# A change to a kernel

A Trainium2 kernel in raw Bass. Each change is traced through the code before it is run; then its result is given, and at the end why.

## The kernel

This version passes the check below. Parts that the changes do not touch are left out, as marked.

~~~python
from contextlib import ExitStack
import concourse.bass as bass
from concourse import mybir
ALU = mybir.AluOpType
ACT = mybir.ActivationFunctionType
AX = mybir.AxisListType
F32 = mybir.dt.float32
F16 = mybir.dt.float16
I32 = mybir.dt.int32
P = 128
DIM = 512
HEADS = 16
# ... lines 13 to 26 left out
EXPERTS = 8
TOPK = 2
FFN = 256
# ... lines 30 to 34 left out
TOKENS = 4096
SLOT_TILES = (TOKENS * TOPK // P + EXPERTS - 1 + 1) // 2 * 2
AHEAD = 4
class Ring:
    BANKS = 3
# ... lines 40 to 44 left out
    def at(cls, name, step):
# ... lines 46 to 50 left out
        q, par, last = step
        i = (cls.LAST if last else cls.STEP).index(name)
        bank = i % cls.BANKS
        here = (cls.LAST if last else cls.STEP)[:i]
# ... lines 55 to 57 left out
    def before(cls, name, step):
# ... lines 59 to 67 left out
        first = isinstance(step[0], int) and step[0] == 0 and step[1] == 0
        names = cls.FRONT if first else cls.STEP
        held = latest(names, len(names) - cls.BANKS + 1 + i % cls.BANKS)
        return held, 0 if held in cls.FRONT else -1
def build(nc, x, qkv_w, qkv_nw, proj_w, proj_nw, norm_w, s, w_gate, w_gu, w_dn, w_sgu, w_sdn, out):
    B, N, C = x.shape
    NCH = N // P
    QKV = qkv_w.shape[0]
    E = w_gate.shape[1]
    QT = QKV // P
    x_steps = x.rearrange("b (n p) c -> n p b c", p=P)
    x1_dram = nc.dram_tensor("x1_dram", [B * N, C], F32, kind="Internal").ap()
# ... lines 80 to 86 stand in the diff
    sgu = w_sgu.rearrange("(k p) (h g c) -> g h p k c", p=P, h=2, c=FFN)
    sdn = w_sdn.rearrange("(g f p) c -> g p f c", p=P, f=FT)
    setup_ctx = ExitStack()
    with ExitStack() as kept:
        def sb(ctx, name, shape, dt=F32):
            return ctx.enter_context(nc.sbuf_tensor(name, shape, dt))
        setup_sems = []
        def sem(ctx, name):
            s_ = ctx.enter_context(nc.semaphore(name))
            if ctx is setup_ctx:
                setup_sems.append(s_)
            return s_
        ident = sb(kept, "ident", [P, P])
        ones = sb(kept, "ones", [P, P])
        logits = sb(kept, "logits", [P, B, NCH, E])
        wmax = sb(kept, "wmax", [P, 4, NCH])
# ... lines 103 to 137 left out
        with setup_ctx as c:
# ... lines 139 to 200 left out
            def _(act):
                with nc.allow_non_contiguous_dma(reason="small vectors laid out as columns"):
                    act.dma_start(s_b[:], s.rearrange("(a h) -> a h", a=1).to_broadcast([P, HEADS])).then_inc(in_small, 16)
# ... lines 204 to 207 left out
                    for dst, src in ((qnw_b, qkv_nw), (nw_b, norm_w), (pnw_b, proj_nw)):
                        act.dma_start(dst[:], src.rearrange("(a h) -> a h", a=1).to_broadcast([P, DIM])).then_inc(in_small, 16)
# ... lines 210 to 230 left out
            def _(pool):
# ... lines 232 to 241 left out
                pool.affine_select(out=minus16[:], in_=minus16[:], compare_op=ALU.not_equal, fill=-1.0, base=0,
                                   pattern=[[-1, P]], channel_multiplier=1).then_inc(ident_ready, 1)
# ... lines 244 to 254 left out
            def _(v):
                steps = [0]
                def link(ins):
                    steps[0] += 1
                    ins.then_inc(dve, 1)
                    v.wait_ge(dve, steps[0])
# ... lines 261 to 288 left out
                v.tensor_reduce(gmax[:], wg[:], AX.XY, ALU.max, apply_absolute_value=True).then_inc(gmax_ready, 1)
# ... lines 290 to 315 left out
            def _(pe):
                pe.wait_ge(ident_ready, 1)
                pe.wait_ge(sums_ready, WPARTS)
                pe.matmul(tot[:], ones[:], asum[:], start=True, stop=True).then_inc(tot_ready, 1)
# ... lines 320 to 341 left out
def attention(nc, ctx, sb, sem, k):
# ... lines 343 to 346 left out
    x_steps, x1_steps, xn_steps, NCH, B = k["x_steps"], k["x1_steps"], k["xn_steps"], k["NCH"], k["B"]
    wmax, xT_dram = k["wmax"], k["xT_dram"]
# ... lines 349 to 355 left out
    with ExitStack() as c:
# ... lines 357 to 406 left out
        full = [sem(c, f"ring_full{i}") for i in range(Ring.BANKS)]
# ... lines 408 to 418 left out
        S = {n: sem(c, n) for n in names.split()}
# ... lines 420 to 434 left out
        READ = {"xnT": "xnT_ready", "rt": "logits_ready", "q": "q_ready", "k": "k_ready", "v": "v_ready",
                "kTr": "kS_ready", "kv": "kvm_ready", "ot": "oT_ready", "onT": "yl_ready", "proj": "x1_ready"}
# ... lines 437 to 447 left out
        def filled(eng, name, st):
            b, n = Ring.at(name, st)
            eng.wait_ge(full[b], n + 1)
            return ring[b]
        @block.sync
        def _(sp):
# ... lines 454 to 466 left out
            def load_weights(q, par):
                n = 2 * q + par
                for w, size, a in zip(flat, PART, START):
                    sp.dma_start(wraw[:, par, a:a + size], w[:, bass.ds(n * size, size)]).then_inc(wraw_in[par], 16)
# ... lines 471 to 502 left out
            for par in range(2):
                sp.wait_ge(xn_out[par], 16 * (NCH // 2))
                sp.wait_ge(x1_out[par], 16 * NCH)
                sp.wait_ge(xT_out[par], 16 * (NCH // 2))
# ... lines 507 to 778 left out
        def _(v):
# ... lines 780 to 782 left out
            def norm_stats(q, par):
# ... lines 784 to 790 left out
                v.tensor_scalar(ve[:, par], var, LN_EPS, None, ALU.add).then_inc(S["ve_ready"], 1)
# ... lines 792 to 796 left out
                v.tensor_scalar(hv2[:, par], hv[:, par], F32_EPS, None, ALU.add).then_inc(S["hv2_ready"], 1)
            def norm(q, par):
# ... lines 799 to 803 left out
                for u in range(B):
                    v.tensor_scalar(xn[:, par, u], xl[:, par, u], mv[:, par, u, 0:1], rstd[:, par, u:u + 1],
                                    ALU.subtract, ALU.mult).then_inc(S["xn_ready"], 1)
# ... lines 807 to 840 left out
            def weight_scales():
# ... lines 842 to 846 left out
                v.wait_ge(S["wmax_ready"], NCH)
                v.tensor_reduce(wtop[:], wmax[:], AX.X, ALU.max).then_inc(S["top_ready"], 1)
# ... lines 849 to 877 left out
            def masked_kv(u, q, par, st):
# ... lines 879 to 881 left out
                v.tensor_tensor(kvm[:, u], bank[:].rearrange("p (g e) -> p g e", g=KT),
                                bmask[:, None, :].to_broadcast([P, KT, P]), ALU.mult).then_inc(S["kvm_ready"], 1)
# ... lines 884 to 901 left out
            def second_norm(u, q, par):
# ... lines 903 to 906 left out
                v.tensor_scalar(z2[:, c1], ss2[:, c1], 1.0 / DIM, F32_EPS, ALU.mult, ALU.add).then_inc(S["z2_ready"], 1)
# ... lines 908 to 917 left out
            def residual(u, q, par, st):
# ... lines 919 to 924 left out
                v.scalar_tensor_tensor(out=x1[:, u], in0=bank[:], scalar=g2[:, c1], in1=xr[:, u],
                                       op0=ALU.mult, op1=ALU.add).then_inc(S["x1_ready"], 1)
# ... lines 927 to 982 left out
        def _(pool):
# ... lines 984 to 988 left out
            def decayed_q(q, par):
                n = 2 * q + par
                pool.wait_ge(S["q_ready"], 2 * n + 2)
                pool.tensor_tensor(qlam[:, par].rearrange("p g (u t) -> p g u t", u=B),
                                   qT[:, par].rearrange("p g (u t) -> p g u t", u=B),
                                   lamq[:, :, None, :].to_broadcast([P, KT, B, P]), ALU.mult
                                   ).then_inc(S["qlam_ready"], 1)
            def update(u, q, par):
                n = 2 * q + par
                pool.wait_ge(S["kvm_ready"], 2 * n + u + 1)
                pool.tensor_tensor(state[:, u], state[:, u], lamT[:, :, None].to_broadcast([P, KT, P]), ALU.mult
                                   ).then_inc(S["decayed"], 1)
                pool.wait_ge(S["decayed"], 2 * n + u + 1)
                pool.tensor_tensor(state[:, u], state[:, u], kvm[:, u], ALU.add).then_inc(state_ready[u], 1)
# ... lines 1003 to 1017 left out
                update(1, q, par)
            run_steps(pool, prologue, step)
            pool.wait_ge(S["top_ready"], 1)
# ... lines 1021 to 1028 stand in the diff
    TT = B * NCH
    UNITS = SLOT_TILES + AHEAD
    raw, raw_in = k["raw"], k["raw_in"]
    wscale, gate_inv, up_inv, out_inv = k["wscale"], k["gate_inv"], k["up_inv"], k["out_inv"]
# ... lines 1033 to 1035 left out
    with ExitStack() as c:
        WG = sb(c, "WG", [P, GROUPS + EXPERTS, KT, 2, 2 * FFN], F16)
        WD = sb(c, "WD", [P, GROUPS + EXPERTS, FT, 2, DIM], F16)
        posi = sb(c, "posi", [P, TOPK, TT], I32)
        slots = sb(c, "slots", [P, UNITS, 2], I32)
        unit_e = sb(c, "unit_e", [P, UNITS], I32)
# ... lines 1042 to 1044 left out
        idx = sb(c, "idx", [P, 2, 1], I32)
        xg = sb(c, "xg", [P, 2, DIM])
        idx_ready = sem(c, "idx_ready")
        xg_in = [sem(c, f"xg_in{i}") for i in range(2)]
        def index(v, q, par):
            r = 2 * q + par
            v.tensor_copy(idx[:, par], slots[:, bass.ds(r, 1), 0]).then_inc(idx_ready, 1)
        def gather(pool, q, par, passed):
            r = 2 * q + par
            wait_apart(pool, idx_ready, r + 1, passed)
            pool.indirect_dma_start(out=xg[:, par], out_offset=None, in_=xn_dram,
                                    in_offset=bass.IndirectOffsetOnAxis(ap=idx[:, par, 0:1], axis=0)
                                    ).then_inc(xg_in[par], 16)
        def at_step(a, n):
            return a[n] if isinstance(n, int) else a[bass.ds(n, 1)][0]
        def load_tokens(sp, half, par, n):
            sp.dma_start(xT[:, par], at_step(xT_dram, n)).then_inc(x_ins[half][par], 16)
            sp.dma_start(x1[:, par], at_step(x1_steps, n)).then_inc(x_ins[half][par], 16)
        def gate_up(pe, gu, x, w, tokens):
            for h in range(2):
                for f in range(FT):
                    a0 = h * FFN + f * P
                    for kk in range(KT):
                        for a, b in PASSES:
                            ins = pe.matmul(gu[:, h, f * tokens:(f + 1) * tokens],
                                            w[:, kk, b, a0:a0 + P],
                                            x[:, kk, a], start=(kk == 0 and (a, b) == PASSES[0]),
                                            stop=(kk == KT - 1 and (a, b) == PASSES[-1]))
            return ins
        def gate_up_rows(pe, gu, bank, x, w, parts):
            done = [(kk, a, b) for kk in range(KT) for a, b in PASSES]
            for i in parts:
                kk, a, b = done[i]
                ins = pe.matmul(gu[bank][:], x(kk, a), w[:, 0, kk, b, :],
                                start=(i == 0), stop=(i == len(done) - 1))
            return ins
        def down(pe, y, act_hl, w, first, last):
            for f in range(FT):
                for a, b in PASSES:
                    ins = pe.matmul(y[:], act_hl[a][:, f, :], w[:, f, b, :] if len(w.shape) == 4 else w[:, 0, f, b, :],
                                    start=(first and f == 0 and (a, b) == PASSES[0]),
# ... lines 1086 to 1091 stand in the diff
                sg = sb(c, f"sg_{half}", [P, FT, B * P])
                actv = sb(c, f"actv_{half}", [P, 2, FT, B * P])
                ah = sb(c, f"ah_{half}", [P, 2, FT, B * P], F16)
                al = sb(c, f"al_{half}", [P, 2, FT, B * P], F16)
                ys = sb(c, f"ys_{half}", [P, B, DIM])
                gu = [c.enter_context(nc.psum_tensor(f"gu{i}_{half}", [P, 2, FT * B * P], F32)) for i in range(2)]
                yp = [c.enter_context(nc.psum_tensor(f"yp{i}_{half}", [P, DIM], F32)) for i in range(2)]
                names = "gu_full act_ready sg_ready ah_ready al_ready y_full y_read sp_passed pool_passed"
                S = {x: sem(c, x) for x in names.split()}
                x_in = x_ins[half]
                y_out = [sem(c, f"y_out{i}") for i in range(B)]
                if half == 0:
                    high = sem(c, "high")
                    split = sem(c, "split")
                    room = WG[:, GROUPS + EXPERTS - 5:].rearrange("p g k s c -> p (g k s c)").bitcast(F32)
                    R, used_room = {}, 0
                    for x, shape in dict(
                            beats=[TT, EXPERTS, EXPERTS], ties=[TT, EXPERTS, EXPERTS], mx=[TT], shifted=[TT, EXPERTS],
                            pexp=[TT, EXPERTS], psum_=[TT], prec=[TT], prob=[TT, EXPERTS], rank=[TT, EXPERTS],
                            chosen=[TOPK, TT, EXPERTS], sel=[TT, EXPERTS], wsel=[TT, EXPERTS], wsum=[TT], wrecip=[TT],
# ... lines 1112 to 1118 stand in the diff
                        names_ = "abc"[:len(shape)]
                        flat_ = room[:, used_room:used_room + size]
                        R[x] = flat_ if len(shape) == 1 else flat_.rearrange(
                            f"p ({' '.join(names_)}) -> p {' '.join(names_)}", **dict(zip(names_[1:], shape[1:])))
                        used_room += size
                    over = room[:, 0:2 * TT * EXPERTS * EXPERTS]
                    R["picked"] = over[:, 0:TOPK * TT * EXPERTS].rearrange("p (k t e) -> p k t e", k=TOPK, t=TT)
                    R["pickedc"] = over[:, TOPK * TT * EXPERTS:2 * TOPK * TT * EXPERTS].rearrange(
# ... lines 1127 to 1134 stand in the diff
                    const_chain = sem(c, "const_chain")
                    shifted_ready = sem(c, "shifted_ready")
# ... lines 1137 to 1146 stand in the diff
                    gy = room[:, 0:2 * B * TOPK].rearrange("p (u i) c -> p u i c", u=B)
                    x1o = room[:, 2 * B * TOPK:2 * B * TOPK + 2 * B].rearrange("p (s u) c -> p s u c", s=2)
                    yo = xg
                    S |= {x: sem(c, x) for x in "gidx_ready ysum_ready own_ready oldsum_ready old_ready".split()}
# ... lines 1151 to 1153 left out
                def run_steps(eng, step):
                    step(0, 0, True, False)
                    step(0, 1, False, False)
                    with eng.Fori(1, HALF // 2 - 1) as q:
                        step(q, 0, False, False)
                        step(q, 1, False, False)
                    step(HALF // 2 - 1, 0, False, False)
                    step(HALF // 2 - 1, 1, False, True)
                def unit(q, par, g):
                    return GROUPS * (2 * q + par) + g
                def early(q, par):
                    return isinstance(q, int) and 2 * q + par < 2
                def pieces(g, late_only):
                    if late_only:
                        late = g - GROUPS // 2
                        return range(late * PIECES // 2, (late + 1) * PIECES // 2) if late >= 0 else ()
                    more = PIECES - GROUPS
                    return range(g + min(g, more), g + 1 + min(g + 1, more))
                block = c.enter_context(nc.Block())
                @block.sync
                def _(sp):
                    def load(q, par):
                        n = 2 * q + par
                        if half == 0 or not (isinstance(n, int) and n == 0):
                            load_tokens(sp, half, par, n + n0)
                        if half == 1:
                            sp.dma_start(x1o[:, par], at_step(x1_steps, n)).then_inc(xo_in[par], 16)
                    def raw_shared(g):
                        sp.wait_ge(split, PIECES * (g - 1))
                        load_group(sp, k, g)
                    def raw_routed(q, par):
                        e = 2 * q + par
                        wait_apart(sp, split, PIECES * (e + GROUPS - 1), S["sp_passed"])
# ... lines 1187 to 1190 left out
                    if half == 0:
                        for g in range(2, GROUPS):
                            raw_shared(g)
                    def step(q, par, first, last):
# ... lines 1195 to 1203 stand in the diff
                                sp.wait_ge(S["y_read"], B * n)
# ... lines 1205 to 1213 stand in the diff
                                dst = at_step(x1_steps, n + n0)
                            else:
                                sp.wait_ge(S["own_ready"], B * n + u + 1)
                                dst = at_step(out_steps, n + n0)
                            sp.dma_start(dst[:, u], ys[:, u]).then_inc(y_out[u], 16)
                            if half == 1:
# ... lines 1220 to 1227 stand in the diff
                            sp.wait_ge(yo_out[u], 16 * HALF)
                @block.tensor
                def _(pe):
                    if half == 0:
                        pe.wait_ge(split, PIECES)
                    pe.wait_ge(x_in[0], 32)
                    gate_up(pe, gu[0], xT[:, 0], WG[:, 0], B * P).then_inc(S["gu_full"], 1)
                    def step(q, par, first, last):
                        n = 2 * q + par
                        for g in range(GROUPS):
                            i = unit(q, par, g)
                            if not (last and g == GROUPS - 1):
                                g1 = (g + 1) % GROUPS
# ... lines 1241 to 1243 left out
                                elif half == 0 and first:
                                    pe.wait_ge(split, PIECES * (g1 + 1))
                                if not (first and g == 0):
                                    pe.wait_ge(S["act_ready"], i)
                                gate_up(pe, gu[g1 % 2], xT[:, p1], WG[:, g1], B * P).then_inc(S["gu_full"], 1)
                            pe.wait_ge(S["al_ready"], i + 1)
                            for u in range(B):
                                if g == 0 and not first:
                                    pe.wait_ge(S["y_read"], B * (n - 1) + u + 1)
                                rows = slice(u * P, (u + 1) * P)
                                ins = down(pe, yp[u], (ah[:, g % 2, :, rows], al[:, g % 2, :, rows]), WD[:, g],
                                           g == 0, g == GROUPS - 1)
                                if g == GROUPS - 1:
                                    ins.then_inc(S["y_full"], 1)
                            if half == 0 and isinstance(i, int) and i == GROUPS:
                                pe.wait_ge(sel_ready, 1)
                                pe.wait_ge(const_ready, 1)
# ... lines 1261 to 1266 stand in the diff
                    def high_part(place, b, i, gu_scale, dn_scale):
                        dst = WG[:, place, i, 0, :] if i < KT else WD[:, place, i - KT, 0, :]
                        act.activation(dst, raw[:, b, i], ACT.Copy, scale=gu_scale if i < KT else dn_scale).then_inc(high, 1)
# ... lines 1270 to 1272 left out
                            high_part(g, g % 2, i, wscale[:, 2:3], wscale[:, 3:4])
                    def high_routed(q, par, i):
                        e = 2 * q + par
                        place = e + GROUPS
# ... lines 1277 to 1282 stand in the diff
                        act.activation(dst, raw[:, par:par + 1, i], ACT.Copy,
                                       scale=wscale[:, 0:1] if i < KT else wscale[:, 1:2]).then_inc(high, 1)
                    if half == 0:
                        high_group(0)
# ... lines 1287 to 1289 left out
                    def step(q, par, first, last):
                        for g in range(GROUPS):
                            i = unit(q, par, g)
# ... lines 1293 to 1297 left out
                            if half == 0:
                                if first and g < GROUPS - 2:
# ... lines 1300 to 1304 left out
                def _(v):
                    steps = [0]
                    def link(ins):
                        steps[0] += 1
                        ins.then_inc(rc, 1)
                        v.wait_ge(rc, steps[0])
                    def low_part(place, b, i, gu_scale, dn_scale):
                        w = WG[:, place, i] if i < KT else WD[:, place, i - KT]
                        v.scalar_tensor_tensor(out=w[:, 1, :], in0=raw[:, b, i], scalar=gu_scale if i < KT else dn_scale,
                                               in1=w[:, 0, :], op0=ALU.mult, op1=ALU.subtract).then_inc(split, 1)
# ... lines 1315 to 1318 left out
                    def low_routed(q, par, i):
                        e = 2 * q + par
                        v.wait_ge(high, PIECES * (e + GROUPS) + i + 1)
# ... lines 1322 to 1326 left out
                        v.scalar_tensor_tensor(out=w[:, 0, 1, :], in0=raw[:, par, i],
                                               scalar=wscale[:, 0:1] if i < KT else wscale[:, 1:2],
                                               in1=w[:, 0, 0, :], op0=ALU.mult, op1=ALU.subtract).then_inc(split, 1)
# ... lines 1330 to 1337 left out
                    def compare():
                        of, by = R["prob"][:, :, :, None], R["prob"][:, :, None, :]
                        v.wait_ge(const_ready, 1)
# ... lines 1341 to 1345 left out
                    def ranks():
# ... lines 1347 to 1349 left out
                        v.tensor_scalar(R["sel"], R["rank"], float(TOPK), None, ALU.is_lt).then_inc(sel_ready, 1)
                        v.wait_ge(sel_ready, 1)
                    def combine_weights():
                        link(v.tensor_tensor(R["wsel"], R["sel"], R["prob"], ALU.mult))
                        link(v.tensor_reduce(R["wsum"], R["wsel"], AX.X, ALU.add))
                        link(v.reciprocal(R["wrecip"], R["wsum"]))
                        link(v.tensor_tensor(R["comb"], R["wsel"], R["wrecip"][:, :, None].to_broadcast([P, TT, EXPERTS]),
                                             ALU.mult))
                    def positions():
                        v.wait_ge(counts_ready, 1)
                        link(v.tensor_copy(R["tots"], rp[:, 1, :].rearrange("p (t e) -> p t e", e=EXPERTS)))
                        a, b, d = R["tots"], R["cumA"], 1
                        while d < TT:
                            v.tensor_copy(b[:, 0:d], a[:, 0:d])
                            link(v.tensor_tensor(b[:, d:], a[:, d:], a[:, 0:TT - d], ALU.add))
                            a, b, d = b, (R["cumB"] if b is R["cumA"] else R["cumA"]), 2 * d
                        v_counts = a[:, TT - 1]
                        link(v.tensor_tensor(R["used"], v_counts[:, :, None].to_broadcast([P, EXPERTS, TT]),
                                             R["steps128"][:, None, :].to_broadcast([P, EXPERTS, TT]), ALU.is_gt))
                        link(v.tensor_reduce(R["tiles"], R["used"], AX.X, ALU.add))
                        link(v.tensor_tensor(R["before"], R["lower"],
                                             R["tiles"][:, None, :].to_broadcast([P, EXPERTS, EXPERTS]), ALU.mult))
                        link(v.tensor_reduce(R["base"], R["before"], AX.X, ALU.add))
                        v.tensor_tensor(R["ends"], R["base"], R["tiles"], ALU.add)
                        link(v.tensor_tensor(R["pos"], a[:], R["tots"], ALU.subtract))
                        link(v.tensor_tensor(R["pos"], R["pos"], rp[:, 0, :].rearrange("p (t e) -> p t e", e=EXPERTS),
                                             ALU.add))
                        link(v.tensor_scalar(R["base"], R["base"], float(P), None, ALU.mult))
                        link(v.tensor_tensor(R["pos"], R["pos"], R["base"][:, None, :].to_broadcast([P, TT, EXPERTS]),
                                             ALU.add))
                    def send():
# ... lines 1381 to 1395 stand in the diff
                                        ).then_inc(shifted_ready, 1)
                        low_group(0)
                        low_group(1)
                    def token_outputs(q, par):
                        n = 2 * q + par
                        for u in range(B):
# ... lines 1402 to 1404 left out
                            v.scalar_tensor_tensor(out=ys[:, u], in0=yp[u][:], scalar=out_inv[:, 1:2], in1=x1[:, par, u],
                                                   op0=ALU.mult, op1=ALU.add).then_inc(S["y_read"], 1)
                        if half == 1:
                            for u in range(B):
                                v.wait_ge(S["y_read"], B * n + u + 1)
                                v.wait_ge(gy_in[u], 64 * (n + 1))
                                v.tensor_tensor(ys[:, u], ys[:, u], gy[:, u, 0], ALU.add).then_inc(S["ysum_ready"], 1)
                                v.wait_ge(S["ysum_ready"], B * n + u + 1)
                                v.tensor_tensor(ys[:, u], ys[:, u], gy[:, u, 1], ALU.add).then_inc(S["own_ready"], 1)
                    def gather_places(q, par, u):
                        n = 2 * q + par
                        v.wait_ge(gy_in[u], 64 * n)
                        for i, m in enumerate((n + n0, n)):
                            col = posi[:].rearrange("p k (u n) -> p k u n", u=B)[:, :, u, bass.ds(m, 1)]
                            ins = v.tensor_copy(gidx[:, u, TOPK * i:TOPK * (i + 1)], col[:, :, 0])
                        ins.then_inc(S["gidx_ready"], 1)
                    def step(q, par, first, last):
# ... lines 1422 to 1424 left out
                        for g in range(GROUPS):
                            i = unit(q, par, g)
# ... lines 1427 to 1432 left out
                            v.tensor_tensor(al[:, g % 2], actv[:, g % 2], ah[:, g % 2], ALU.subtract
                                            ).then_inc(S["al_ready"], 1)
                            if g == 0 and not first:
                                token_outputs(*((q, 0) if par == 1 else (q - 1, 1)))
                            if half == 0:
                                if first and g < GROUPS - 2:
                                    low_group(g + 2)
                                for piece in pieces(g, early(q, par)):
                                    low_routed(q, par, piece)
# ... lines 1442 to 1449 stand in the diff
                            token_outputs(q, par)
                    run_steps(v, step)
                @block.gpsimd
# ... lines 1453 to 1460 stand in the diff
                        pool.affine_select(out=R["lower"], in_=R["lower"], compare_op=ALU.is_gt, fill=0.0, base=0,
# ... lines 1462 to 1478 stand in the diff
                    def step(q, par, first, last):
                        n = 2 * q + par
                        for u in range(B):
                            if not first:
# ... lines 1483 to 1485 left out
                            for i in range(2 * TOPK):
                                pool.indirect_dma_start(
                                    out=gy[:, u, i], out_offset=None, in_=y_dram,
                                    in_offset=bass.IndirectOffsetOnAxis(ap=gidx[:, u, i:i + 1], axis=0)).then_inc(gy_in[u], 16)
                        for u in range(B):
# ... lines 1491 to 1493 left out
                            pool.tensor_tensor(yo[:, u], x1o[:, par, u], gy[:, u, 2], ALU.add).then_inc(S["oldsum_ready"], 1)
                            pool.wait_ge(S["oldsum_ready"], B * n + u + 1)
                            pool.tensor_tensor(yo[:, u], yo[:, u], gy[:, u, 3], ALU.add).then_inc(S["old_ready"], 1)
                    run_steps(pool, step)
        def routed():
            with ExitStack() as c:
# ... lines 1500 to 1506 left out
                gu = [c.enter_context(nc.psum_tensor(f"rgu{i}", [P, 2 * FFN], F32)) for i in range(2)]
# ... lines 1508 to 1511 left out
                S = {x: sem(c, "r_" + x) for x in names.split()}
# ... lines 1513 to 1521 left out
                def _(sp):
# ... lines 1523 to 1530 left out
                    for par in range(2):
                        sp.wait_ge(y_out[par], 16 * (SLOT_TILES // 2))
                @block.gpsimd
                def _(pool):
# ... lines 1535 to 1541 left out
                    for par in range(2):
                        pool.wait_ge(xg_in[par], 16 * (SLOT_TILES // 2 + 2))
                @block.tensor
                def _(pe):
# ... lines 1546 to 1559 left out
                    gate_up_rows(pe, gu, 0, xs(0), WG[:, place(0)], range(3 * KT)).then_inc(S["gu_full"], 1)
                    def tile(q, par, first, places):
# ... lines 1562 to 1572 left out
                        gate_up_rows(pe, gu, 1 - par, xs(1 - par), WG[:, nxt], REST).then_inc(S["gu_full"], 1)
# ... lines 1574 to 1580 left out
                    def some(h, first):
# ... lines 1582 to 1613 left out
                def _(v):
# ... lines 1615 to 1618 left out
                    def x_low(q, par):
                        r = 2 * q + par
                        v.wait_ge(S["xh_ready"], r + 1)
                        v.scalar_tensor_tensor(out=xh[:, par, 1], in0=xt[:], scalar=X_SCALE, in1=xh[:, par, 0],
                                               op0=ALU.mult, op1=ALU.subtract).then_inc(S["xl_ready"], 1)
# ... lines 1624 to 1629 left out
                    def step(q, par, first):
# ... lines 1631 to 1636 left out
                        v.tensor_tensor(al[:, par], at[par][:], ah[:, par], ALU.subtract).then_inc(S["al_ready"], 1)
# ... lines 1638 to 1664 left out
~~~

## The check

Each version is built for the chip and then run in the instruction-level simulator with its race detector on. The run must end, and the outputs must be finite and agree with the reference within bounds. A version can fail by a data race, a semaphore race, a deadlock, NaN or inf, wrong values, a read of memory that it has not written, or a refusal by the build. The simulator fills memory that was never written with NaN and refuses most reads of bytes that still belong to an earlier tile. The race detector takes semaphore waits and drains, with what follows from them, as order. Queue order serves between TensorE's matmuls and transposes, except in the row-tile case below; on another engine it does not order a compute instruction's write after an earlier compute instruction's read, whatever the distance. It also counts as data races, when nothing orders them, two engines on one PSUM bank and 32-partition quadrant, reads included; two matmuls from different row tiles of one tiling mode into one bank and quadrant; and two Pool instructions in which different Q7 cores both read or both write the same 16 partitions, the cores being counted from each operand's start partition. A wait on an engine's compute instruction covers its earlier compute instructions. Most reads of SBUF or PSUM bytes last written under another tensor's name are refused, padding included.

## Change 1, to the kernel above

~~~diff
--- before.py
+++ after.py
@@ -80,7 +80,6 @@
     xn_dram = nc.dram_tensor("xn_dram", [B * N, C], F32, kind="Internal").ap()
     xT_dram = nc.dram_tensor("xT_dram", [NCH, P, KT, 2, B * P], F16, kind="Internal").ap()
     y_dram = nc.dram_tensor("y_dram", [SLOT_TILES * P, C], F32, kind="Internal").ap()
-    slot_dram = nc.dram_tensor("slot_dram", [(SLOT_TILES + AHEAD) * P, 2], I32, kind="Internal").ap()
     out_steps = out.rearrange("b (n p) c -> n p b c", p=P)
     x1_steps = x1_dram.rearrange("(b n p) c -> n p b c", b=B, p=P)
     xn_steps = xn_dram.rearrange("(b n p) c -> n p b c", b=B, p=P)
@@ -1021,8 +1020,8 @@
             pool.partition_all_reduce(wall[:], wtop[:], P, R_MAX).then_inc(S["all_ready"], 1)
 def experts(nc, sb, sem, k):
     ident, ones, logits, wmax = k["ident"], k["ones"], k["logits"], k["wmax"]
-    x1_steps, out_steps, xT_dram, xn_dram, y_dram, slot_dram = (
-        k[x] for x in "x1_steps out_steps xT_dram xn_dram y_dram slot_dram".split())
+    x1_steps, out_steps, xT_dram, xn_dram, y_dram = (
+        k[x] for x in "x1_steps out_steps xT_dram xn_dram y_dram".split())
     w_gu, w_dn, w_sgu, w_sdn, NCH, B = (k[x] for x in "w_gu w_dn w_sgu w_sdn NCH B".split())
     GROUPS = w_sdn.shape[0] // FFN
     HALF = NCH // 2
@@ -1086,6 +1085,7 @@
                                     stop=(last and f == FT - 1 and (a, b) == PASSES[-1]))
             return ins
         FIRST, REST = range(0, 6), range(6, 3 * KT)
+        PAIRS = TOPK * TT // (GROUPS * (HALF - 4))
         def shared(half):
             n0 = half * HALF
             with ExitStack() as c:
@@ -1112,7 +1112,7 @@
                             comb=[TT, EXPERTS], cumA=[TT, EXPERTS], cumB=[TT, EXPERTS], tots=[TT, EXPERTS],
                             used=[EXPERTS, TT], tiles=[EXPERTS], lower=[EXPERTS, EXPERTS], before=[EXPERTS, EXPERTS],
                             base=[EXPERTS], ends=[EXPERTS], pos=[TT, EXPERTS], posk=[TOPK, TT], unitf=[UNITS],
-                            steps128=[TT], unit_no=[UNITS], earlier=[P]).items():
+                            steps128=[TT], earlier=[P]).items():
                         size = 1
                         for d in shape:
                             size *= d
@@ -1127,8 +1127,18 @@
                         "p (k t e) -> p k t e", k=TOPK, t=TT)
                     R["passed"] = over[:, 2 * TOPK * TT * EXPERTS:2 * TOPK * TT * EXPERTS + UNITS * EXPERTS].rearrange(
                         "p (n e) -> p n e", e=EXPERTS)
-                    payload = sb(c, f"payload_{half}", [P, TOPK, TT, 2], I32)
-                    blank = sb(c, f"blank_{half}", [P, UNITS * 2], I32)
+                    tokens = sb(c, f"tokens_{half}", [P, TOPK * TT])
+                    weights = sb(c, f"weights_{half}", [P, TOPK * TT])
+                    rowi = sb(c, f"rowi_{half}", [P, TOPK * TT], I32)
+                    rowf = sb(c, f"rowf_{half}", [P, TOPK * TT])
+                    tilef = sb(c, f"tilef_{half}", [P, TOPK * TT])
+                    row_no = sb(c, f"row_no_{half}", [P, P])
+                    unit_no = sb(c, f"unit_no_{half}", [P, UNITS])
+                    late = WG[:, GROUPS + EXPERTS - 2:].rearrange("p g k s c -> p (g k s c)").bitcast(F32)
+                    at_row = xg[:].rearrange("p b (m r) -> p b m r", m=PAIRS)
+                    at_unit = late[:, 0:2 * PAIRS * UNITS].rearrange("p (b m n) -> p b m n", b=2, m=PAIRS)
+                    sent = late[:, 2 * PAIRS * UNITS:6 * PAIRS * UNITS].rearrange("p (b m v n) -> p b m v n", b=2, m=PAIRS, v=2)
+                    slot_ps = c.enter_context(nc.psum_tensor("slot_ps", [P, 2, UNITS], F32))
                     rp = c.enter_context(nc.psum_tensor("rp", [P, 2, TT * EXPERTS], F32))
                     rc = sem(c, "routing_chain")
                     const_ready = sem(c, "const_ready")
@@ -1137,10 +1147,14 @@
                     pexp_ready = sem(c, "pexp_ready")
                     sel_ready = sem(c, "sel_ready")
                     counts_ready = sem(c, "counts_ready")
-                    payload_ready = sem(c, "payload_ready")
-                    blank_out = sem(c, "blank_out")
-                    slot_out = sem(c, "slot_out")
-                    slot_in = sem(c, "slot_in")
+                    row_ready = sem(c, "row_ready")
+                    tile_ready = sem(c, "tile_ready")
+                    unit_ready = sem(c, "unit_ready")
+                    sent_ready = sem(c, "sent_ready")
+                    sent_used = sem(c, "sent_used")
+                    slots_ready = sem(c, "slots_ready")
+                    zero_ready = sem(c, "zero_ready")
+                    units_ready = sem(c, "units_ready")
                 else:
                     gidx = sb(c, f"gidx_{half}", [P, B, 2 * TOPK], I32)
                     room = raw[:].rearrange("p b i c -> p (b i) c")
@@ -1195,9 +1209,6 @@
                         n = 2 * q + par
                         if half == 0:
                             raw_routed(q, par)
-                            if last:
-                                sp.wait_ge(slot_out, 16 * TOPK * TT)
-                                sp.dma_start(slots[:], slot_dram.rearrange("(a p) b -> p a b", p=P)).then_inc(slot_in, 16)
                         if not last:
                             q1, p1 = (q, 1) if par == 0 else (q + 1, 0)
                             if not first:
@@ -1205,9 +1216,6 @@
                                 if half == 1:
                                     sp.wait_ge(S["old_ready"], B * n)
                             load(q1, p1)
-                        if first and half == 0:
-                            sp.wait_ge(const_ready, 1)
-                            sp.dma_start(slot_dram.rearrange("(p a) b -> p (a b)", p=P), blank[:]).then_inc(blank_out, 16)
                         for u in range(B):
                             if half == 0:
                                 sp.wait_ge(S["y_read"], B * n + u + 1)
@@ -1220,8 +1228,6 @@
                                 sp.wait_ge(S["old_ready"], B * n + u + 1)
                                 sp.dma_start(at_step(out_steps, n)[:, u], yo[:, u]).then_inc(yo_out[u], 16)
                     run_steps(sp, step)
-                    if half == 0:
-                        sp.wait_ge(slot_in, 16)
                     for u in range(B):
                         sp.wait_ge(y_out[u], 16 * HALF)
                         if half == 1:
@@ -1261,6 +1267,19 @@
                                 flat = R["sel"].rearrange("p t e -> p (t e)")
                                 pe.matmul(rp[:, 0, :], R["earlier"], flat, start=True, stop=True)
                                 pe.matmul(rp[:, 1, :], ones[:], flat, start=True, stop=True).then_inc(counts_ready, 1)
+                            if half == 0 and isinstance(i, int) and i == 2 * GROUPS - 1:
+                                pe.wait_ge(zero_ready, 1)
+                                pe.matmul(slot_ps[:].rearrange("p b n -> p (b n)"), ones[:],
+                                          sent[:, 0, 0].rearrange("p b n -> p (b n)"), start=True, stop=False,
+                                          skip_group_check=True).then_inc(sent_used, 1)
+                            if half == 0 and not isinstance(i, int):
+                                c_ = unit(q, par, g) - 2 * GROUPS
+                                pe.wait_ge(sent_ready, c_ + 1)
+                                for m in range(PAIRS):
+                                    ins = pe.matmul(slot_ps[:].rearrange("p b n -> p (b n)"), at_row[:, g % 2, m],
+                                                    sent[:, g % 2, m].rearrange("p b n -> p (b n)"), start=False, stop=False,
+                                                    skip_group_check=True)
+                                ins.then_inc(sent_used, 1)
                     run_steps(pe, step)
                 @block.scalar
                 def _(act):
@@ -1277,6 +1296,8 @@
                         if i == 0:
                             act.wait_ge(raw_in[par], 48 * (q + 1 + GROUPS // 2))
                         if isinstance(e, int):
+                            if e == EXPERTS - 2 and i == 0:
+                                act.wait_ge(sent_used, TOPK * TT // PAIRS + 1)
                             high_part(place, par, i, wscale[:, 0:1], wscale[:, 1:2])
                             return
                         dst = WG[:, bass.ds(place, 1), i, 0, :] if i < KT else WD[:, bass.ds(place, 1), i - KT, 0, :]
@@ -1381,15 +1402,34 @@
                         whole = [P, TOPK, TT, EXPERTS]
                         v.tensor_tensor(R["picked"], R["chosen"], R["pos"][:, None].to_broadcast(whole), ALU.mult)
                         link(v.tensor_tensor(R["pickedc"], R["chosen"], R["comb"][:, None].to_broadcast(whole), ALU.mult))
-                        v.tensor_reduce(payload[:].bitcast(F32)[:, :, :, 1], R["pickedc"], AX.X, ALU.add)
+                        v.tensor_reduce(weights[:].rearrange("p (k t) -> p k t", k=TOPK), R["pickedc"], AX.X, ALU.add)
                         link(v.tensor_reduce(R["posk"], R["picked"], AX.X, ALU.add))
-                        v.tensor_copy(posi[:], R["posk"]).then_inc(payload_ready, 1)
+                        link(v.tensor_copy(posi[:], R["posk"]))
+                        link(v.tensor_single_scalar(rowi[:], posi[:].rearrange("p k t -> p (k t)"), P - 1,
+                                                    ALU.bitwise_and))
+                        v.tensor_copy(rowf[:], rowi[:]).then_inc(row_ready, 1)
+                        v.wait_ge(row_ready, 1)
+                        link(v.tensor_tensor(tilef[:], R["posk"].rearrange("p k t -> p (k t)"), rowf[:], ALU.subtract))
+                        v.tensor_scalar(tilef[:], tilef[:], 1.0 / P, None, ALU.mult).then_inc(tile_ready, 1)
+                    def place_pairs(q, par, g):
+                        chunk = GROUPS * (2 * (q - 1) + par) + g
+                        some, b = bass.ds(PAIRS * chunk, PAIRS), g % 2
+                        if g == 0 and par == 0:
+                            v.wait_ge(sent_used, chunk + 1)
+                        else:
+                            v.wait_ge(sent_used, chunk)
+                        v.tensor_tensor(at_row[:, b], row_no[:, None, :].to_broadcast([P, PAIRS, P]),
+                                        rowf[:, some][:, :, None].to_broadcast([P, PAIRS, P]), ALU.is_equal)
+                        v.tensor_tensor(at_unit[:, b], unit_no[:, None, :].to_broadcast([P, PAIRS, UNITS]),
+                                        tilef[:, some][:, :, None].to_broadcast([P, PAIRS, UNITS]), ALU.is_equal
+                                        ).then_inc(unit_ready, 1)
                     def unit_experts():
                         full = [P, UNITS, EXPERTS]
                         link(v.tensor_tensor(R["passed"], R["ends"][:, None, :].to_broadcast(full),
-                                             R["unit_no"][:, :, None].to_broadcast(full), ALU.is_le))
+                                             unit_no[:, :, None].to_broadcast(full), ALU.is_le))
                         link(v.tensor_reduce(R["unitf"], R["passed"], AX.X, ALU.add))
-                        v.tensor_scalar(unit_e[:], R["unitf"], float(EXPERTS - 1), float(GROUPS), ALU.min, ALU.add)
+                        v.tensor_scalar(unit_e[:], R["unitf"], float(EXPERTS - 1), float(GROUPS), ALU.min, ALU.add
+                                        ).then_inc(units_ready, 1)
                     if half == 0:
                         link(v.tensor_reduce(R["mx"], lg, AX.X, ALU.max))
                         v.tensor_tensor(R["shifted"], lg, R["mx"][:, :, None].to_broadcast([P, TT, EXPERTS]), ALU.subtract
@@ -1442,8 +1482,13 @@
                             if half == 0 and isinstance(i, int) and i < 2 * GROUPS:
                                 (probabilities, compare, compare_equal, ranks, combine_weights, positions, send,
                                  unit_experts)[i]()
+                            if half == 0 and not isinstance(i, int):
+                                place_pairs(q, par, g)
                             if half == 0 and last and g == 1:
-                                v.wait_ge(slot_in, 16)
+                                v.wait_ge(sent_used, TOPK * TT // PAIRS + 1)
+                                v.tensor_copy(slots[:].bitcast(F32)[:, :, 1], slot_ps[:, 1])
+                                v.tensor_copy(slots[:, :, 0], slot_ps[:, 0]).then_inc(slots_ready, 1)
+                                v.wait_ge(slots_ready, 1)
                                 index(v, 0, 0)
                                 index(v, 0, 1)
                         if last:
@@ -1453,8 +1498,7 @@
                 def _(pool):
                     if half == 0:
                         pool.memset(R["earlier"], 1.0)
-                        pool.memset(R["lower"], 1.0)
-                        pool.memset(blank[:], 0).then_inc(const_chain, 1)
+                        pool.memset(R["lower"], 1.0).then_inc(const_chain, 1)
                         pool.wait_ge(const_chain, 1)
                         pool.affine_select(out=R["earlier"], in_=R["earlier"], compare_op=ALU.is_gt, fill=0.0, base=0,
                                            pattern=[[1, P]], channel_multiplier=-1)
@@ -1462,17 +1506,28 @@
                                            pattern=[[1, EXPERTS], [-1, EXPERTS]], channel_multiplier=0)
                         pool.iota(R["steps128"], [[P, TT]], base=0, channel_multiplier=0,
                                   allow_small_or_imprecise_dtypes=True)
-                        pool.iota(R["unit_no"], [[1, UNITS]], base=0, channel_multiplier=0,
+                        pool.iota(unit_no[:], [[1, UNITS]], base=0, channel_multiplier=0,
                                   allow_small_or_imprecise_dtypes=True)
-                        pool.iota(payload[:, :, :, 0], [[0, TOPK], [NCH * P, B], [P, NCH]], base=0, channel_multiplier=1
-                                  ).then_inc(const_ready, 1)
-                        pool.wait_ge(payload_ready, 1)
-                        pool.wait_ge(blank_out, 16)
-                        for kk in range(TOPK):
-                            for t in range(TT):
-                                pool.indirect_dma_start(
-                                    out=slot_dram, out_offset=bass.IndirectOffsetOnAxis(ap=posi[:, kk, t:t + 1], axis=0),
-                                    in_=payload[:, kk, t, :], in_offset=None).then_inc(slot_out, 16)
+                        pool.iota(row_no[:], [[1, P]], base=0, channel_multiplier=0,
+                                  allow_small_or_imprecise_dtypes=True)
+                        pool.iota(tokens[:], [[0, TOPK], [NCH * P, B], [P, NCH]], base=0, channel_multiplier=1,
+                                  allow_small_or_imprecise_dtypes=True).then_inc(const_ready, 1)
+                        pool.wait_ge(units_ready, 1)
+                        pool.memset(sent[:, 0, 0], 0.0).then_inc(zero_ready, 1)
+                        def place_pairs(q, par, g):
+                            chunk = GROUPS * (2 * (q - 1) + par) + g
+                            some, b = bass.ds(PAIRS * chunk, PAIRS), g % 2
+                            wide = [P, PAIRS, UNITS]
+                            pool.wait_ge(unit_ready, chunk + 1)
+                            pool.tensor_tensor(sent[:, b, :, 0], at_unit[:, b],
+                                               tokens[:, some][:, :, None].to_broadcast(wide), ALU.mult)
+                            pool.tensor_tensor(sent[:, b, :, 1], at_unit[:, b],
+                                               weights[:, some][:, :, None].to_broadcast(wide), ALU.mult
+                                               ).then_inc(sent_ready, 1)
+                        with pool.Fori(1, HALF // 2 - 1) as q:
+                            for par in range(2):
+                                for g in range(GROUPS):
+                                    place_pairs(q, par, g)
                         for par in range(2):
                             gather(pool, 0, par, S["pool_passed"])
                         return
~~~

### Trace

1. Hunks in order.
 - `slot_dram` goes, in the build and in `experts`.
 - `PAIRS` is new.
 - `unit_no` leaves the `R` carve.
 - `payload` and `blank` go. `tokens`, `weights`, `rowi`, `rowf`, `tilef`, `row_no` and `unit_no` come as SBUF tensors, `late`/`at_unit`/`sent` as views of `WG`, `at_row` as a view of `xg`, and `slot_ps` in PSUM.
 - Semaphores `payload_ready`, `blank_out`, `slot_out`, `slot_in` are swapped for eight new ones.
 - SP loses the blank store, the slot load and the waits.
 - PE gains a zeroing matmul and PAIRS matmuls per unit.
 - ACT gains a wait at expert 6.
 - DVE gains `place_pairs`, a longer `send`, and the `slots` copy.
 - Pool loses the scatters and gains iotas, a memset and products.

2. Constants. `yp` has two entries indexed by `u in range(B)`, so B = 2. TT = 4096/128 = 32, NCH = 16, HALF = 8. Eight functions are indexed by `i < 2 * GROUPS`, so GROUPS = 4. PAIRS = 64/(4·4) = 4. SLOT_TILES = (64+8)//2*2 = 72, UNITS = 76. `Fori(1, HALF // 2 - 1)` runs q = 1, 2, so n = 2..5 with 4 groups: 16 chunks of 4 pairs = 64. All pairs are covered, and the last slice is 60..63.

3. Do the views fit? `xg` is [P,2,512], split as 4×128: exact. `late` is places 10 and 11, 4096 F32. `at_unit` takes 0..608 and `sent` 608..1824. That stays inside place 10 (2048 F32).

4. What else lives there? `room` starts at place 7, so place 10 is room offset 6144. Adding the carve: beats and ties reach 4096, `chosen` ends at 5728, `sel` 5984, `wsel` 6240, `comb` 6560, `cumA` 6816, `cumB` 7072, `pos` 7992, `posk` 8056, `unitf` 8132, `steps128` 8164, `earlier` 8292. `late` use spans 6144..7968, so it overlays `wsel` through `pos`. Is each dead by then? Pool's memset of `sent[:, 0, 0]` follows `pool.wait_ge(units_ready, 1)`, an increment on the last instruction of `unit_experts`, after every reader of those arrays. DVE's first `at_unit` write waits `sent_used` 1, which follows `zero_ready`, hence `units_ready`. PE's operands `sel` and `earlier` lie outside. No overlap is live.

5. Buffer turns. `sent_used` is 1 after the zero matmul and j+2 after chunk j. Chunk 0 (q=1, par 0, g 0) waits 1. Chunk 1 uses b = 1 and waits 1. Chunk 2 reuses b = 0 and waits 2, chunk 0 done. Chunk 8 waits 9, chunk 7 done, stronger than needed. Chunk 15 waits 15, chunk 13 done. Pool writes `sent` only after `unit_ready` chunk+1, behind DVE's wait, so PE's earlier reads are ordered too. `unit_ready` sits on the later of two DVE instructions and covers `at_row`; PE gets it through `sent_ready`. Every reuse carries a semaphore chain.

6. Expert weights overwriting `late`. Step n writes place n+4; steps 2..5 reach places 6..9, room offsets below 6144. Step 6 writes place 10, and `e == EXPERTS - 2 and i == 0` is met at g = 0, whose pieces are range(0, 2). It waits 64/4+1 = 17, the total of `sent_used`. At 17 PE has read `sent`, and Pool had read `at_unit` before that. Place 11 is not used by the views. Closed by that wait.

7. Does PE stall in a cycle? At i = 7 PE waits `zero_ready`, needing DVE's eighth function. DVE there needs `gu_full` 8 (issued earlier), ACT's high pieces, and raw expert 1 from SP. SP's step 1 needs y_read 2, given by `token_outputs` at DVE i = 4, and split 24, given by the shared groups. PE is not in that loop. In the middle (n = 4, g = 0), DVE's wait for 9 needs PE's chunk 7, which needs DVE's chunk 7 and Pool; PE put out the `gu_full` and `y_full` that DVE takes first before chunk 7. ACT's wait for 17 needs chunk 15 at step 5, before ACT's step 6 work is wanted. No cycle.

8. DVE `send`. `posi`, `rowi` are linked; `rowf` is waited by `row_ready`; the `tilef` difference is linked. The final `tilef` scale has no DVE wait on `tile_ready`. Is it read unordered by `place_pairs`? `unit_experts` then runs `link`, whose wait is on a later DVE instruction and covers it. `weights` is covered by the next link, and Pool sees it through `units_ready`. `bitwise_and` acts on int32 in and out, which the Trainium skill calls exact in raw-bit mode.

9. Pool. `tokens`, `row_no`, `unit_no` precede `const_ready`, which `compare` waits. Pool's own later read of `tokens` follows `units_ready`, downstream of that. The iota pattern 2·2·16 = 64 matches (k, b, n), the flat order of `posi`. All Pool operands start at partition 0, so cores keep their own partitions. Pool touches no PSUM.

10. Values. Output row r, column (v, n) sums over p of `at_row[p, r]` times `sent[p, v, n]`: token and weight at row r of tile n. Each slot gets at most one nonzero term, and unfilled ones 0, as the blank store gave. Token numbers are at most 4095; fp32 operands hold them. Position/128 is exact. The zeroing matmul has `start=True` on all 128 partitions and 152 columns, so later `start=False` adds. DVE reads `slot_ps` after 17, with no later PE write.

11. PSUM space. `gu` 2×4096 bytes, `yp` 2×2048, `rp` 2048, `slot_ps` 608: eight banks if each tensor takes whole banks. Does `slot_ps`, allocated before `rp`, push `rp` across a bank? That depends on the allocator's padding, which no printed line shows; with padding exactly 8 banks are filled.

12. SBUF. WG 98304, WD 49152, `raw` 24576 (inferred), `posi`/`slots`/`unit_e`/`idx` 1176, `xg` 4096, `xT` and `x1` 8192 each, `sg` 2048, `actv` 4096, `ah`, `al` 2048 each, `ys` 4096: 208024. `ident`, `ones`, `logits`, `wmax` add 2304: 210328. New buffers are 5·256 + 512 + 304 = 2096: 212424, against about 208 KiB usable by the skill. Hidden kept tensors have about 400 bytes left. The printed ones (`wscale`, three inverses) are tens of bytes. Close, but not shown to overflow.

13. Tail. `gather` into `xg` waits `idx_ready`, after DVE's wait for 17, so `at_row` reads are over. `slots` is copied, `slots_ready` waited, then indexed. No remaining wait names a removed semaphore.

14. Weighing. No ordering or value fault is found. What remains is the build: about 400 bytes of SBUF slack and a full PSUM. The riskiest new access is `at_unit`/`sent` inside WG place 10, closed by `act.wait_ge(sent_used, TOPK * TT // PAIRS + 1)` and by `units_ready`. The forecast is a pass, with a build refusal next in likelihood.

Verdict before the run: it passes the check (chance of passing: 75 in 100).

### Result

The version passed the check. It also gave the right result on a Trainium2 chip.

## Why change 1 passed

A near version failed with a data race:

~~~text
RaceCondition: Single-core race (core 0)
WRITE(WG) without proper synchronization with prior op READ(WG) which is Pool instruction #193, but this WRITE is only synchronized with Pool instructions through #191.
Prior Instruction I-6856 :  PL TensorTensor out=[dt.float32@WG_set+21772:[[24576, 128], [152, 4], [1, 76]]] in=[dt.float32@WG_set+20784:[[24576, 128], [1, 304]], dt.float32@weights_0_set:R[Pool_tmp_6857][[64, 128], [1, 4], [0, 76]]] op=AluOpType.mult  update:S[sent_ready]++1
[cut]
~~~

From that version to this one:

~~~diff
--- before.py
+++ after.py
@@ -1297,4 +1297,6 @@
                             act.wait_ge(raw_in[par], 48 * (q + 1 + GROUPS // 2))
                         if isinstance(e, int):
+                            if e == EXPERTS - 2 and i == 0:
+                                act.wait_ge(sent_used, TOPK * TT // PAIRS + 1)
                             high_part(place, par, i, wscale[:, 0:1], wscale[:, 1:2])
                             return
~~~

The easiest place to break is the reuse of WG. `late = WG[:, GROUPS + EXPERTS - 2:]` puts `at_unit` and `sent` in place 10, where expert 6's weights go later. The line that keeps it right is `act.wait_ge(sent_used, TOPK * TT // PAIRS + 1)` under `if e == EXPERTS - 2 and i == 0`: 64/4 + 1 = 17, the whole count, zeroing matmul included. PE's last increment follows its wait for the 16th `sent_ready`, which sits on Pool's second product, so 17 covers Pool's reads and PE's.

The near version lacks just those two lines. In the message the input starts at element 20784. Place 10 starts at 10·2048 = 20480, and `at_unit` buffer 1 lies 304 further. The output 21772 = 20480 + 608 + 608 + 76 is `sent` buffer 1, value 1. So the read is the weights product of an odd chunk, likely the last, chunk 15; the unnamed writer is likely `high_part` for expert 6. That it was ordered through #191 fits: a wait on the `gu_full` for step 6, issued before PE's wait for chunk 15, reaches only chunk 14 (likely, as ACT's step lines are partly left out).

The rule, that a write after another engine's read needs order from semaphore waits or drains, with what follows from them, comes from the check and the message.

The trace in hindsight. The forecast was right, and by the real cause: step 6 picked the overlay on place 10 and closed it with the wait for 17. Step 4 gave the other half, the routing arrays dead before Pool and DVE write there.



Step 2's B and GROUPS, and step 12's `raw` size, were inferred from use, not printed. Step 12's sum recounts to 212424 bytes, about 400 under the usable 212,800 or so, without the hidden tensors; step 11 left the PSUM padding open. The pass settles that both fit the build, but not how the allocator pads. The chip result, right on Trainium2, bears on this version only; no chip run of the near version is shown.

To carry over. When scratch is moved into a buffer that is filled again later, find the later writes into those bytes and check that each writing engine is ordered, by waits or drains, directly or through other engines, after the last read of every engine that reads the scratch.
